# A change to a kernel

A Trainium2 kernel in Tile for eight cores. Each change is traced through the code before it is run; then its result is given, and at the end why.

## The inputs

From the reference program:

~~~python
kernel_name = 'mk_conv_attn_hybrid_d2_conv_nchw256_r4_436eb7'
~~~

The reference program's inputs, by name, type and shape, before any split over the cores:

~~~text
x: bfloat16 [16, 64, 16, 16]
L0_conv_W1: bfloat16 [64, 64]
L0_conv_b1: bfloat16 [64]
L0_conv_Wl: bfloat16 [9, 256, 128]
L0_conv_bl: bfloat16 [9, 128]
L0_conv_Wr: bfloat16 [9, 256, 128]
L0_conv_Wf: bfloat16 [128, 256]
L0_conv_bf: bfloat16 [256]
L0_conv_W2: bfloat16 [64, 64]
L0_conv_b2: bfloat16 [64]
L1_attn_W_in: bfloat16 [64, 256]
L1_attn_b_in: bfloat16 [256]
L1_attn_W_conv: bfloat16 [128, 128]
L1_attn_b_conv: bfloat16 [128]
L1_attn_A_log: bfloat16 [128, 16]
L1_attn_W_bc: bfloat16 [128, 32]
L1_attn_b_bc: bfloat16 [32]
L1_attn_W_dt: bfloat16 [128, 128]
L1_attn_b_dt: bfloat16 [128]
L1_attn_W_out: bfloat16 [128, 64]
L1_attn_b_out: bfloat16 [64]
L1_ffn_Wr: bfloat16 [64, 8]
L1_ffn_br: bfloat16 [8]
L1_ffn_ln_g: bfloat16 [8, 64]
L1_ffn_ln_b: bfloat16 [8, 64]
L1_ffn_W1: bfloat16 [8, 64, 256]
L1_ffn_b1: bfloat16 [8, 256]
L1_ffn_W2: bfloat16 [8, 256, 64]
L1_ffn_b2: bfloat16 [8, 64]
~~~

## The kernel

This version passes the check below.

~~~python
import contextlib
import ml_dtypes
import numpy as np
import concourse.bass as bass
import concourse.tile as tile
from concourse import mybir
F = mybir.ActivationFunctionType
A = mybir.AluOpType
BF = mybir.dt.bfloat16
F32 = mybir.dt.float32
EDGES = [("A", "B"), ("B", "A"), ("A", "C"), ("C", "A"), ("B", "C"), ("C", "B"), ("A", "A"), ("B", "B"), ("C", "C")]
NODES = {"A": (0, 32), "B": (32, 48), "C": (48, 64)}
TYPES = "ABC"
def input_shard_spec():
    return {"x": (("core_a", "core_b", "hbm"), None, None, None)}
def const_tables():
    eye = np.eye(128, dtype=np.float32)
    M = np.zeros((128, 134), np.float32)
    mask = np.zeros((128, 134), np.float32)
    ind9 = np.zeros((128, 128), np.float32)
    for b in range(2):
        M[np.arange(64), 64 * b + np.arange(64)] = 1
        mask[64 * b : 64 * b + 64, 64 * b : 64 * b + 64] = 1
        for ti, t in enumerate(TYPES):
            lo, hi = NODES[t]
            M[lo:hi, 128 + 2 * ti + b] = 1.0 / (hi - lo)
            mask[64 * b : 64 * b + 64, 128 + 2 * ti + b] = 1
            for i, e in enumerate(EDGES):
                if e[1] == t:
                    ind9[i, 64 * b + lo : 64 * b + hi] = 1
    pair = np.kron(np.eye(64), np.full((2, 2), 0.5)).astype(np.float32)
    bd = np.kron(np.eye(2), np.full((64, 64), 1.0 / 64)).astype(np.float32)
    bd0 = np.zeros((128, 128), np.float32)
    bd0[0:64] = 1.0 / 64
    cent = eye - bd
    Ez = np.zeros((128, 248), np.float32)
    Ez[np.arange(128), 120 + np.arange(128) // 16] = 1
    diag8 = np.tile(np.eye(8, dtype=np.float32).reshape(1, 64), (128, 1))
    S = np.zeros((128, 16, 8, 16), np.float32)
    for k in range(128):
        S[k, k // 8, k % 8, :] = 1
    b16 = lambda v: np.ascontiguousarray(v.reshape(128, -1).astype(ml_dtypes.bfloat16))
    raw = lambda v: np.ascontiguousarray(v).view(ml_dtypes.bfloat16)
    t1 = dict(pair=raw(pair), ident=b16(eye), M=b16(M), mask=b16(mask))
    t4 = dict(cent=b16(cent))
    t5 = dict(ind9=b16(ind9))
    t2 = dict(bd=b16(bd), bd0=b16(bd0), Ez=b16(Ez), diag8=b16(diag8))
    t3 = dict(S=b16(S))
    out = []
    for t in (t1, t2, t3, t4, t5):
        pos, cols = {}, 0
        for k, v in t.items():
            pos[k] = (cols, cols + v.shape[1])
            cols += v.shape[1]
        out.append((np.concatenate(list(t.values()), axis=1), pos))
    return out
def kernel(tc, ins, outs):
    nc = tc.nc
    out = outs[0]
    (c1v, c1p), (c2v, c2p), (c3v, c3p), (c4v, _), (c5v, _) = const_tables()
    with (
        tc.sbuf_pool(name="w", bufs=1) as wp,
        tc.sbuf_pool(name="s", bufs=2) as sp,
        tc.sbuf_pool(name="c", bufs=3) as cp,
        tc.sbuf_pool(name="a", bufs=12) as ap_,
        tc.psum_pool(name="big", bufs=3) as pbig,
        tc.psum_pool(name="mm", bufs=2) as pmm,
        tc.psum_pool(name="y", bufs=3) as py,
    ):
        def mm(dt=F32):
            return pmm.tile([128, 512], dt, name="mm")
        def big():
            return pbig.tile([128, 2, 256], F32, name="big")
        def W(shape, name, dt=BF):
            return wp.tile(shape, dt, name=name)
        ordered = contextlib.ExitStack()
        ordered.enter_context(tc.manual_schedule())
        q = nc.sync
        g = nc.gpsimd
        dup = lambda ap, n: ap.unsqueeze(0).broadcast_to([2, *n])
        half = lambda t: t[:]
        x = W([128, 256], "x")
        q.dma_start(out=x[:], in_=ins["x"][:].rearrange("b c h w -> (b c) (h w)"))
        c1 = W(list(c1v.shape), "c1")
        q.dma_start(out=c1[:], in_=nc.inline_tensor(c1v, "const_table_1")[:])
        w1d = W([128, 64], "w1d")
        q.dma_start(out=w1d[:], in_=dup(ins["L0_conv_W1"][:], [64, 64]))
        nc.scalar.preload_act_table_set("natural_log_exp_and_others")
        w1T = W([128, 129], "w1T")
        nc.vector.memset(w1T[64:128, :], 0.0)
        g.dma_start(out=w1T[0:64, 128:129], in_=ins["L0_conv_b1"][:].unsqueeze(1))
        wr = W([128, 9, 2, 128], "wr")
        for t in range(3):
            q.dma_start(out=wr[:, 3 * t : 3 * t + 3], in_=ins["L0_conv_Wr"][3 * t : 3 * t + 3].rearrange("i (p j) h -> p i j h", j=2))
        wl = W([128, 9, 2, 128], "wl")
        for t in range(3):
            q.dma_start(out=wl[:, 3 * t : 3 * t + 3], in_=ins["L0_conv_Wl"][3 * t : 3 * t + 3].rearrange("i (p j) h -> p i j h", j=2))
        w2bd = W([128, 128], "w2bd")
        nc.vector.memset(w2bd[:], 0.0)
        for b in range(2):
            r = slice(64 * b, 64 * b + 64)
            q.dma_start(out=w2bd[r, r], in_=ins["L0_conv_W2"][:])
        cent = W([128, 128], "cent")
        q.dma_start(out=cent[:], in_=nc.inline_tensor(c4v, "const_table_4")[:])
        cent = cent[:]
        wz = W([128, 512], "wz")
        nc.vector.memset(wz[:], 0.0)
        wf = W([128, 256], "wf")
        q.dma_start(out=wf[:], in_=ins["L0_conv_Wf"][:])
        bl = W([9, 128], "bl")
        g.dma_start(out=bl[:], in_=ins["L0_conv_bl"][:])
        ind9 = W([9, 128], "ind9")
        g.dma_start(out=ind9[:], in_=nc.inline_tensor(c5v[0:9], "const_table_5")[:])
        bfr = W([1, 256], "bfr")
        g.dma_start(out=bfr[:], in_=ins["L0_conv_bf"][:].unsqueeze(0))
        b2col = W([128, 1], "b2col")
        g.dma_start(out=b2col[:], in_=dup(ins["L0_conv_b2"][:].unsqueeze(1), [64, 1]))
        ones = W([1, 256], "ones")
        nc.vector.memset(ones[:], 1.0)
        epsb = W([128, 1], "epsb", F32)
        nc.vector.memset(epsb[:], 1e-5)
        vec = W([32, 128], "vec")
        nc.vector.memset(vec[:], 0.0)
        wfu = W([128, 2, 128], "wfu")
        nc.gpsimd.memset(wfu[:], 0.0)
        wing = W([128, 2, 128], "wing")
        nc.vector.memset(wing[:], 0.0)
        R = W([128, 2, 72], "R")
        nc.vector.memset(R[:], 0.0)
        win = W([128, 256], "win")
        q.dma_start(out=win[:], in_=dup(ins["L1_attn_W_in"][:], [64, 256]))
        wconv = W([128, 128], "wconv")
        q.dma_start(out=wconv[:], in_=ins["L1_attn_W_conv"][:])
        c2 = W(list(c2v.shape), "c2")
        q.dma_start(out=c2[:], in_=nc.inline_tensor(c2v, "const_table_2")[:])
        wdt = W([128, 128], "wdt")
        q.dma_start(out=wdt[:], in_=ins["L1_attn_W_dt"][:])
        wbc = W([128, 32], "wbc")
        q.dma_start(out=wbc[:], in_=ins["L1_attn_W_bc"][:])
        lgb = W([16, 64], "lgb")
        q.dma_start(out=lgb[0:8, :], in_=ins["L1_ffn_ln_g"][:])
        q.dma_start(out=lgb[8:16, :], in_=ins["L1_ffn_ln_b"][:])
        w1f = W([64, 8, 256], "w1f")
        q.dma_start(out=w1f[:], in_=ins["L1_ffn_W1"][:].rearrange("e d h -> d e h"))
        b1f = W([8, 256], "b1f")
        q.dma_start(out=b1f[:], in_=ins["L1_ffn_b1"][:])
        wrt = W([64, 8], "wrt")
        q.dma_start(out=wrt[:], in_=ins["L1_ffn_Wr"][:])
        brr = W([1, 8], "brr")
        q.dma_start(out=brr[:], in_=ins["L1_ffn_br"][:].unsqueeze(0))
        wout = W([128, 64], "wout")
        q.dma_start(out=wout[:], in_=ins["L1_attn_W_out"][:])
        woT = W([64, 129], "woT")
        q.dma_start(out=woT[:, 128:129], in_=ins["L1_attn_b_out"][:].unsqueeze(1))
        bo = W([1, 72], "bo")
        q.dma_start(out=bo[:, 0:64], in_=ins["L1_attn_b_out"][:].unsqueeze(0))
        c3 = W(list(c3v.shape), "c3")
        q.dma_start(out=c3[:], in_=nc.inline_tensor(c3v, "const_table_3")[:])
        w2f = W([128, 8, 2, 64], "w2f")
        q.dma_start(out=w2f[:], in_=ins["L1_ffn_W2"][:].rearrange("e (p j) d -> p e j d", j=2))
        b2f = W([8, 64], "b2f")
        q.dma_start(out=b2f[:], in_=ins["L1_ffn_b2"][:])
        g.dma_start(out=vec[0:16, :], in_=ins["L1_attn_A_log"][:].rearrange("(g c) n -> g (c n)", c=8))
        g.dma_start(out=vec[16:18, :], in_=ins["L1_attn_b_in"][:].rearrange("(a b) -> a b", a=2))
        g.dma_start(out=vec[18:19, :], in_=ins["L1_attn_b_conv"][:].unsqueeze(0))
        g.dma_start(out=vec[19:20, :], in_=ins["L1_attn_b_dt"][:].unsqueeze(0))
        g.dma_start(
            out=vec[20:22, :].rearrange("k (c n) -> k c n", n=16),
            in_=ins["L1_attn_b_bc"][:].rearrange("(k n) -> k n", k=2).unsqueeze(1).broadcast_to([2, 8, 16]),
        )
        part1 = lambda k: c1[:, c1p[k][0] : c1p[k][1]]
        part2 = lambda k: c2[:, c2p[k][0] : c2p[k][1]]
        pair = part1("pair").bitcast(F32)
        ident, M, mask = part1("ident"), part1("M"), part1("mask")
        bd, bd0, Ez, diag8 = (part2(k) for k in ("bd", "bd0", "Ez", "diag8"))
        S = c3[:].rearrange("p (g m) -> p g m", g=16)
        junk = py.tile([128, 512], F32, name="yp")
        def warm(n, cols=512):
            for _ in range(n):
                nc.tensor.matmul(junk[:, 0:cols], wz[:, 0:128], wz[:, 0:cols], start=True, stop=True)
        warm(5)
        warm(2, 256)
        warm(1, 128)
        st = W([128, 6], "st", F32)
        nc.vector.bn_stats(st[:], x[:])
        mv = W([128, 2], "mv", F32)
        nc.vector.bn_aggr(mv[:], st[:])
        nc.vector.scalar_tensor_tensor(mv[:, 1:2], mv[:, 0:1], mv[:, 0:1], mv[:, 1:2], A.mult, A.add)
        pw1 = mm(BF)
        pg = mm()
        nc.tensor.matmul(pg[:, 0:2], pair, mv[:], start=True, stop=True)
        nc.tensor.transpose(pw1[0:64, 0:128], w1d[:], ident)
        nc.scalar.copy(w1T[0:64, 0:128], pw1[0:64, 0:128])
        pxc = big()
        pxcv = pxc[:, 0, :]
        warm(2, 256)
        pw1b = big()
        nc.tensor.matmul(pw1b[:, 0, 0:134], w1T[:, 0:128], M, start=True, stop=True)
        pb1 = big()
        nc.tensor.matmul(pb1[0:1, 0, 0:134], w1T[:, 128:129], M, start=True, stop=True)
        po = py.tile([128, 512], F32, name="yp")
        warm(3, 256)
        gm = W([128, 2], "gm", F32)
        nc.vector.tensor_copy(gm[:], pg[:, 0:2])
        gv = W([128, 1], "gv", F32)
        nc.vector.scalar_tensor_tensor(gv[:], gm[:, 0:1], gm[:, 0:1], gm[:, 1:2], A.mult, A.subtract)
        gr = W([128, 1], "gr", F32)
        nc.scalar.activation(gr[:], gv[:], F.Ln, bias=epsb[:], scale=-1.0)
        nc.scalar.activation(gr[:], gr[:], F.Exp, scale=-0.5)
        w1bd = W([128, 134], "w1bd")
        nc.vector.tensor_mul(w1bd[:], pw1b[:, 0, 0:134], mask)
        b1row = W([1, 134], "b1row")
        nc.scalar.copy(b1row[:], pb1[0:1, 0, 0:134])
        xn = W([128, 256], "xn")
        nc.vector.tensor_scalar(xn[:], x[:], gm[:, 0:1], gr[:], A.subtract, A.mult)
        xv = xn[:].rearrange("p (f j) -> p j f", j=2)
        hf = W([128, 2, 134], "hf")
        phs = []
        for j in range(2):
            ph = mm()
            nc.tensor.matmul(ph[:, 0:134], xv[:, j, :], w1bd[:], start=True, stop=False)
            nc.tensor.matmul(ph[:, 0:134], ones[:, 0:128], b1row[:], start=False, stop=True)
            (nc.vector.tensor_copy if j == 0 else nc.scalar.copy)(hf[:, j, :], ph[:, 0:134])
        ov = po[:, 0:128].rearrange("p (b n) -> p b n", b=2)
        nc.tensor.matmul(po[:, 0:128], bl[:], ind9[:], start=True, stop=False)
        pf = big()
        nc.tensor.matmul(pf[:, 0, :], ones[:, 0:128], bfr[:], start=True, stop=False)
        for i, (src, dst) in enumerate(EDGES):
            lo, hi = NODES[dst]
            for j in range(2):
                nc.tensor.matmul(
                    ov[:, :, lo:hi], wr[:, i, j, :],
                    hf[:, j, 0:128].rearrange("p (b n) -> p b n", b=2)[:, :, lo:hi],
                    start=False, stop=False,
                )
        for i, (src, dst) in enumerate(EDGES):
            lo, hi = NODES[dst]
            m = 128 + 2 * TYPES.index(src)
            for j in range(2):
                nc.tensor.matmul(
                    ov[:, :, lo:hi], wl[:, i, j, :],
                    hf[:, j, m : m + 2].unsqueeze(2).broadcast_to([128, 2, hi - lo]),
                    start=False, stop=(i == 8 and j == 1),
                )
        pw2 = mm(BF)
        nc.tensor.transpose(pw2[:, 0:128], w2bd[:], ident)
        w2T = W([128, 128], "w2T")
        nc.vector.tensor_copy(w2T[:], pw2[:, 0:128])
        orl = W([128, 128], "orl")
        nc.scalar.activation(orl[:], po[:, 0:128], F.Relu, scale=1.0 / 3)
        pT2 = mm(BF)
        nc.tensor.transpose(pT2[:, 0:128], win[:, 0:128], ident)
        winT = W([128, 128], "winT")
        nc.vector.tensor_copy(winT[:], pT2[:, 0:128])
        nc.tensor.matmul(pf[:, 0, :], orl[:], wf[:], start=False, stop=True)
        pw2c = mm()
        nc.tensor.matmul(pw2c[:, 0:128], w2T[:], cent, start=True, stop=True)
        w2c = W([128, 128], "w2c")
        nc.scalar.copy(w2c[:], pw2c[:, 0:128])
        of = W([128, 256], "of")
        nc.vector.tensor_copy(of[:], pf[:, 0, :])
        b2bc = b2col[:, 0:1].broadcast_to([128, 256])
        nc.tensor.matmul(pxcv, cent, x[:], start=True, stop=False)
        nc.tensor.matmul(pxcv, cent, b2bc, start=False, stop=False)
        nc.tensor.matmul(pxcv, w2c[:], of[:], start=False, stop=True)
        pT = mm(BF)
        nc.tensor.transpose(pT[:, 0:32], vec[:], ident[0:32, 0:32])
        vt = W([128, 32], "vt", F32)
        binb = W([128, 1], "binb")
        nc.vector.tensor_copy(binb[:], pT[:, 16:17])
        nc.vector.tensor_copy(vt[:], pT[:, 0:32])
        pwf = mm()
        nc.tensor.matmul(pwf[:, 0:128], winT[:], wconv[:], start=True, stop=True)
        nc.tensor.matmul(pwf[:, 128:129], wconv[:], binb[:], start=True, stop=True)
        for b in range(2):
            r = slice(64 * b, 64 * b + 64)
            nc.vector.tensor_copy(wfu[r, b, :], pwf[r, 0:128])
            nc.gpsimd.tensor_copy(wing[r, b, :], win[r, 128:256])
        sq = W([128, 256], "sq")
        nc.scalar.activation(sq[:], pxcv, F.Square)
        aneg = W([128, 16], "aneg", F32)
        nc.scalar.activation(aneg[:], vt[:, 0:16], F.Exp)
        xcb = W([128, 256], "xcb")
        nc.vector.tensor_copy(xcb[:], pxcv)
        bfu = W([128, 2], "bfu", F32)
        nc.vector.tensor_add(bfu[:, 0:1], pwf[:, 128:129], vt[:, 18:19])
        nc.vector.tensor_scalar(bfu[:, 1:2], bfu[:, 0:1], -1.0, None, A.mult)
        warm(1)
        pvv = big()
        nc.tensor.matmul(pvv[:, 0, :], bd0, sq[:], start=True, stop=True)
        warm(2)
        pz0 = big()
        nc.tensor.matmul(pz0[:, 0, :], wfu[:, 0, :], xcb[:], start=True, stop=True)
        lr = W([128, 2, 256], "lr", F32)
        nc.scalar.activation(lr[:, 0, :], pvv[:, 0, :], F.Ln, bias=epsb[:])
        nc.scalar.activation(lr[:, 0, :], lr[:, 0, :], F.Exp, scale=-0.5)
        nc.tensor.matmul(pvv[:, 1, :], bd, sq[:], start=True, stop=True)
        tch = W([128, 256], "tch")
        pt = py.tile([128, 512], F32, name="yp")
        nc.tensor.matmul(pt[:, 0:256], ident, x[:], start=True, stop=False)
        nc.tensor.matmul(pt[:, 0:256], ident, b2bc, start=False, stop=False)
        nc.tensor.matmul(pt[:, 0:256], w2bd[:], of[:], start=False, stop=True)
        warm(2)
        xl = W([128, 256], "xl")
        wbr = W([128, 2, 8, 16], "wbr")
        nc.gpsimd.tensor_copy(wbr[:], wbc[:].rearrange("p (k n) -> p k n", k=2).unsqueeze(2).broadcast_to([128, 2, 8, 16]))
        w1a = W([128, 8, 256], "w1a")
        nc.gpsimd.memset(w1a[64:128], 0.0)
        xas = [W([128, 256], f"xa{b}") for b in range(2)]
        for b in range(2):
            nc.gpsimd.memset(xas[b][64:128, :], 0.0)
            nc.gpsimd.memset(xas[b][64:65, :], 1.0)
        nvt = W([128, 32], "nvt", F32)
        xc = W([128, 2, 256], "xc")
        dt = W([128, 2, 256], "dt")
        u = W([128, 2, 256], "u")
        gate = W([128, 2, 256], "gate")
        bcs = [[W([128, 256], f"bc{b}{k}") for k in range(2)] for b in range(2)]
        uss = [W([128, 16, 256], f"us{b}") for b in range(2)]
        wo = W([128, 72], "wo")
        brb = W([128, 8], "brb", F32)
        lgbT = W([64, 16], "lgbT", F32)
        b30 = W([128, 1], "b30", F32)
        def sigmoid(src, nbias, shape, name):
            e = sp.tile(shape, F32, name=name)
            nc.scalar.activation(e[:], src, F.Exp, bias=nbias, scale=-1.0)
            nc.scalar.activation(e[:], e[:], F.Ln, bias=1.0)
            nc.scalar.activation(e[:], e[:], F.Exp, scale=-1.0)
            return e
        def front_a(b):
            if b == 0:
                z = W([128, 256], "z0", F32)
                nc.vector.tensor_mul(z[:], pz0[:, 0, :], lr[:, 0, :])
            else:
                pz = big()
                nc.tensor.matmul(pz[:, 0, :], wfu[:, b, :], xl[:], start=True, stop=True)
                z = pz[:, 0, :]
            e = sigmoid(z[:] if b == 0 else z, bfu[:, 1:2], [128, 256], "sg")
            yield
            nc.vector.scalar_tensor_tensor(xc[:, b, :], z[:] if b == 0 else z, bfu[:, 0:1], e[:], A.add, A.mult)
        def front_b(b):
            pdt, pbc = big(), big()
            nc.tensor.matmul(pdt[:, 0, :], wdt[:], xc[:, b, :], start=True, stop=True)
            if b == 0:
                pdt2 = py.tile([128, 512], F32, name="yp")
                nc.tensor.matmul(pdt2[:, 0:256], wdt[:], xc[:, b, :], start=True, stop=True)
            for k in range(2):
                nc.tensor.matmul(pbc[:, k, :], wbr[:, k].rearrange("p c n -> p (c n)"), xc[:, b, :], start=True, stop=True)
            e2 = sp.tile([128, 256], F32, name="sp")
            nc.scalar.activation(e2[:], pdt[:, 0, :], F.Exp, bias=vt[:, 19:20])
            nc.scalar.activation(e2[:], e2[:], F.Ln, bias=1.0)
            m30 = sp.tile([128, 256], F32, name="m30")
            if b == 0:
                for k in range(2):
                    nc.scalar.activation(bcs[b][k][:], pbc[:, k, :], F.Identity, bias=vt[:, 20 + k : 21 + k])
                nc.scalar.copy(tch[:], pt[:, 0:256])
                nc.vector.tensor_scalar(m30[:], pdt2[:, 0:256], vt[:, 19:20], 30.0, A.add, A.max)
                nc.vector.memset(dt[:, b, 0:1], 1e30)
                nc.vector.tensor_tensor(dt[:, b, 1:256], e2[:, 1:256], m30[:, 1:256], A.min)
                nc.vector.scalar_tensor_tensor(u[:, b, 0:1], e2[:, 0:1], m30[:, 0:1], xc[:, b, 0:1], A.min, A.mult)
                nc.vector.tensor_mul(u[:, b, 1:256], dt[:, b, 1:256], xc[:, b, 1:256])
            else:
                nc.scalar.activation(m30[:], pdt[:, 0, :], F.Relu, bias=b30[:])
                for k in range(2):
                    nc.scalar.activation(bcs[b][k][:], pbc[:, k, :], F.Identity, bias=vt[:, 20 + k : 21 + k])
                yield
                nc.vector.scalar_tensor_tensor(dt[:, b, :], m30[:], 30.0, e2[:], A.add, A.min)
                yield
                nc.vector.tensor_mul(u[:, b, :], dt[:, b, :], xc[:, b, :])
            for gi in range(4 if b == 0 else 0, 16):
                nc.sync.dma_start(out=uss[b][:, gi, :], in_=u[8 * gi : 8 * gi + 8, b, :].unsqueeze(1).broadcast_to([8, 16, 256]))
            if b == 1:
                yield
                nc.vector.memset(dt[:, b, 0:1], 1e30)
        def gates_a():
            pgt = big()
            for b in range(2):
                nc.tensor.matmul(pgt[:, b, :], wing[:, b, :], xl[:], start=True, stop=True)
            e = sigmoid(pgt[:], nvt[:, 17:18], [128, 2, 256], "sgg")
            yield
            nc.vector.scalar_tensor_tensor(gate[:], pgt[:], vt[:, 17:18], e[:], A.add, A.mult)
        def prep_a():
            pl = mm(BF)
            nc.tensor.transpose(pl[0:64, 0:16], lgb[:], ident[0:16, 0:16])
            nc.vector.tensor_scalar(lgbT[:, 0:8], pl[0:64, 0:8], (1.0 + 1e-5) ** -0.5, None, A.mult)
            nc.vector.tensor_copy(lgbT[:, 8:16], pl[0:64, 8:16])
            nc.vector.tensor_scalar(nvt[:], vt[:], -1.0, None, A.mult)
            nc.vector.tensor_scalar(aneg[:], aneg[:], -1.0, None, A.mult)
            nc.vector.tensor_scalar(b30[:], vt[:, 19:20], -30.0, None, A.add)
        def prep_w1(es):
            for e in es:
                nc.vector.tensor_scalar(w1a[0:64, e, :], w1f[:, e, :], lgbT[:, e : e + 1], None, A.mult)
        def prep_b():
            zb = W([64, 8, 8], "zb")
            nc.gpsimd.tensor_mul(zb[:], diag8[0:64, :].rearrange("p (e k) -> p e k", e=8), lgbT[:, 8:16].unsqueeze(2).broadcast_to([64, 8, 8]))
            pr = mm()
            c64 = cent[0:64, 0:64]
            nc.tensor.matmul(pr[0:64, 0:8], c64, wrt[:], start=True, stop=True)
            nc.tensor.matmul(pr[64:128, 0:8], c64, wrt[:], start=True, stop=True)
            nc.tensor.matmul(pr[:, 8:16], ones[:, 0:128], brr[:], start=True, stop=True)
            pwT = mm(BF)
            nc.tensor.transpose(pwT[0:64, 0:128], wout[:], ident)
            nc.scalar.copy(R[0:64, 0, 64:72], pr[0:64, 0:8])
            nc.scalar.copy(R[64:128, 1, 64:72], pr[64:128, 0:8])
            nc.scalar.copy(brb[:], pr[:, 8:16])
            nc.scalar.copy(woT[:, 0:128], pwT[0:64, 0:128])
            yield
            pbb = mm()
            nc.tensor.matmul(pbb[0:8, 0:256], ident[0:8, 0:8], b1f[:], start=True, stop=False)
            for e in range(8):
                nc.tensor.matmul(pbb[0:8, 0:256], zb[:, e, :], w1f[:, e, :], start=False, stop=(e == 7))
            b1e = W([8, 256], "b1e")
            nc.scalar.copy(b1e[:], pbb[0:8, 0:256])
            nc.sync.dma_start(out=w1a[64:65, :, :], in_=b1e[:])
            yield
            pwo = mm()
            nc.tensor.matmul(pwo[:, 0:8], woT[:, 0:128], R[0:64, 0, 64:72], start=True, stop=True)
            nc.tensor.matmul(pwo[0:1, 8:16], woT[:, 128:129], R[0:64, 0, 64:72], start=True, stop=True)
            nc.scalar.copy(wo[:, 64:72], pwo[:, 0:8])
            nc.scalar.copy(bo[:, 64:72], pwo[0:1, 8:16])
            yield
        mines = [W([128, 256], f"mine{b}") for b in range(2)]
        nc.gpsimd.tensor_copy(R[0:64, 0, 0:64], ident[0:64, 0:64])
        nc.gpsimd.tensor_copy(R[64:128, 1, 0:64], ident[64:128, 64:128])
        nc.gpsimd.tensor_copy(wo[:, 0:64], wout[:])
        yps, a_, bb_ = {}, {}, {}
        fl = lambda t: t[:].rearrange("p k t -> p (k t)")
        four = lambda t: fl(t).rearrange("p (g t) -> p g t", g=4)
        POOL_BB = (3, 6, 8, 12, 14)
        a1 = W([128, 2, 16, 128], "a1", F32)
        h1 = W([128, 16, 128], "h1")
        tss = [slice(128 * i, 128 * i + 128) for i in range(2)]
        def split(s):
            return (s - 8) // 4, 4 * (s % 4)
        def decay(s):
            b, c = divmod(s, 8)
            pa = big()
            for k in (0, 1, 0, 1) if s > 1 else (0, 1):
                nc.tensor.matmul(pa[:, k, :], S[:, 2 * c + k, :], dt[:, b, :], start=True, stop=True)
            if b == 0:
                a_[s] = ap_.tile([128, 2, 256], F32, name="a")
            for k in range(2):
                gi = 2 * c + k
                sc = aneg[:, gi : gi + 1]
                if b == 0:
                    nc.scalar.activation(a_[s][:, k, :], pa[:, k, :], F.Exp, scale=sc)
                else:
                    nc.scalar.activation(a1[:, :, gi, :], pa[:, k, :].rearrange("p (h t) -> p h t", h=2), F.Exp, scale=sc)
        def drive(s):
            b, c = divmod(s, 8)
            bb = cp.tile([128, 2, 256], BF, name="bb", bufs=6)
            eng = nc.gpsimd if s in POOL_BB else nc.vector
            if s < 2:
                brep = bcs[b][0][:].unsqueeze(1).broadcast_to([128, 2, 256])
                pu = mm()[:].rearrange("p (k t) -> p k t", k=2)
                for k in range(2):
                    nc.tensor.matmul(pu[:, k, :], S[:, 2 * c + k, :], u[:, b, :], start=True, stop=True)
                for k in (0, 1) if s == 0 else (slice(0, 2),):
                    nc.vector.tensor_mul(bb[:, k], pu[:, k], brep[:, k])
            elif b == 0:
                brep = bcs[b][0][:].unsqueeze(1).broadcast_to([128, 2, 256])
                eng.tensor_mul(bb[:], uss[b][:, 2 * c : 2 * c + 2, :], brep)
            else:
                h, g0 = split(s)
                brep = bcs[b][0][:, tss[h]].unsqueeze(1).broadcast_to([128, 4, 128])
                eng.tensor_mul(four(bb), uss[b][:, g0 : g0 + 4, tss[h]], brep)
            bb_[s] = bb
        hs = {}
        def scan(s):
            bb = fl(bb_.pop(s))
            op = nc.vector.tensor_tensor_scan
            if s < 8:
                h = cp.tile([128, 2, 256], BF, name="h")
                a = fl(a_.pop(s))
                for r in (slice(0, 256), slice(256, 512)) if s == 0 else (slice(0, 512),):
                    op(fl(h)[:, r], a[:, r], bb[:, r], 0.0, A.mult, A.add)
                hs[s] = h[:]
                return
            half, g0 = split(s)
            if half == 0:
                h = h1[:, g0 : g0 + 4, :]
                op(h.rearrange("p g t -> p (g t)"), a1[:, 0, g0 : g0 + 4, :].rearrange("p g t -> p (g t)"), bb, 0.0, A.mult, A.add)
                hs[s] = h
            else:
                h = cp.tile([128, 2, 256], BF, name="h")
                for k in range(4):
                    op(fl(h)[:, tss4[k]], a1[:, 1, g0 + k, :], bb[:, tss4[k]], h1[:, g0 + k, 127:128], A.mult, A.add)
                hs[s] = four(h)
        tss4 = [slice(128 * i, 128 * i + 128) for i in range(4)]
        hcs = {}
        def read(s):
            b, c = divmod(s, 8)
            hc = cp.tile([128, 2, 256], BF, name="hc", bufs=6)
            eng = nc.vector if s == 15 else nc.gpsimd
            if b == 0:
                eng.tensor_mul(hc[:], hs.pop(s), bcs[b][1][:].unsqueeze(1).broadcast_to([128, 2, 256]))
            else:
                h, g0 = split(s)
                eng.tensor_mul(four(hc), hs.pop(s), bcs[b][1][:, tss[h]].unsqueeze(1).broadcast_to([128, 4, 128]))
            hcs[s] = hc
        def gather(s):
            hc = hcs.pop(s)
            if s < 8:
                key, g0, n, w = 0, 2 * s, 2, 256
                src = hc[:]
            else:
                h, g0 = split(s)
                key, n, w, src = 1 + h, 4, 128, four(hc)
            if g0 == 0:
                yps[key] = py.tile([128, 512], F32, name="yp")
            for k in range(n):
                gi = g0 + k
                nc.tensor.matmul(yps[key][:, 0:w], Ez[:, 120 - 8 * gi : 248 - 8 * gi], src[:, k, :], start=(gi == 0), stop=(gi == 15))
        eps = 1e-5
        eps2 = W([128, 1], "eps2", F32)
        nc.gpsimd.memset(eps2[:], eps * eps / (1.0 + eps))
        mh = W([128, 2], "mh", F32)
        nc.gpsimd.memset(mh[:], -0.5)
        epk = W([128, 2], "epk", F32)
        nc.gpsimd.memset(epk[:, 0:1], eps * eps / (1.0 + eps))
        nc.gpsimd.memset(epk[:, 1:2], eps)
        def warm2(n):
            for _ in range(n):
                t = big()
                nc.tensor.matmul(t[:].rearrange("p k t -> p (k t)"), wz[:, 0:128], wz[:], start=True, stop=True)
        b8 = lambda t: t.unsqueeze(2).broadcast_to([128, 2, 8])
        class Ffn:
            def __init__(self, b):
                self.b, self.r = b, slice(64 * b, 64 * b + 64)
                self.phs, self.hes, self.pyes, self.pes = {}, {}, {}, {}
            def head(self):
                self.p2 = mm()[:, 0:144].rearrange("p (i d) -> p i d", i=2)
                for i in range(2):
                    nc.tensor.matmul(self.p2[:, i, :], tch[:, tss[i]], R[:, self.b, :], start=(i == 0), stop=False)
                    nc.tensor.matmul(self.p2[:, i, :], ones[:, 0:128], bo[:], start=False, stop=False)
            def tokens(self):
                yg = sp.tile([128, 256], BF, name="yg")
                nc.vector.tensor_mul(yg[:], yps[self.b][:, 0:256], gate[:, self.b, :])
                for i in range(2):
                    nc.tensor.matmul(self.p2[:, i, :], yg[:, tss[i]], wo[:], start=False, stop=(i == 1))
            def stats(self):
                s6 = sp.tile([128, 2, 6], F32, name="s6")
                self.mv2 = sp.tile([128, 2, 2], F32, name="mv2")
                for i in range(2):
                    nc.vector.bn_stats(s6[:, i, :], self.p2[:, i, 0:64])
                for i in range(2):
                    nc.vector.bn_aggr(self.mv2[:, i, :], s6[:, i, :])
                self.rs = sp.tile([128, 2, 2], F32, name="rs")
                var = self.mv2[:, :, 1]
                if self.b == 0:
                    nc.scalar.activation(self.rs[:, 0, :], var, F.Ln, bias=eps2[:])
                    nc.scalar.activation(self.rs[:, 1, :], var, F.Ln, bias=epsb[:])
                    nc.scalar.activation(self.rs[:], self.rs[:], F.Exp, scale=-0.5)
                    nc.scalar.preload_act_table_set("gelu_and_others")
                else:
                    vv = sp.tile([128, 2, 2], F32, name="vv")
                    nc.vector.tensor_tensor(vv[:], var.unsqueeze(1).broadcast_to([128, 2, 2]), epk[:].unsqueeze(2).broadcast_to([128, 2, 2]), A.add)
                    for k in range(2):
                        nc.gpsimd.tensor_tensor(self.rs[:, k, :], vv[:, k, :], mh[:], A.pow)
            def norm(self):
                xt = sp.tile([128, 2, 64], BF, name="xt")
                px = pbig.tile([128, 1024], BF, name="big")
                mv2, rs, p2 = self.mv2, self.rs, self.p2
                xa = xas[self.b]
                if self.b == 0:
                    nmr = sp.tile([128, 2], F32, name="nmr")
                    nc.vector.scalar_tensor_tensor(nmr[:], mv2[:, :, 0], -1.0, rs[:, 0, :], A.mult, A.mult)
                for i in range(2):
                    if self.b == 0:
                        nc.scalar.activation(xt[:, i, :], p2[:, i, 0:64], F.Identity, bias=nmr[:, i : i + 1], scale=rs[:, 0, i : i + 1])
                    else:
                        nc.vector.tensor_scalar(xt[:, i, :], p2[:, i, 0:64], mv2[:, i, 0:1], rs[:, 0, i : i + 1], A.subtract, A.mult)
                    nc.tensor.transpose(px[0:64, tss[i]], xt[:, i, :], ident)
                self.tb = sp.tile([128, 2, 64], BF, name="tb")
                nc.scalar.copy(self.tb[:], p2[:, :, 0:64])
                if self.b == 0:
                    nc.scalar.copy(xa[0:64, :], px[0:64, 0:256])
                else:
                    nc.vector.tensor_copy(xa[0:64, :], px[0:64, 0:256])
            def route(self):
                self.lg = sp.tile([128, 2, 8], F32, name="lg")
                self.m8 = sp.tile([128, 2, 8], F32, name="m8")
                for i in range(2):
                    nc.vector.scalar_tensor_tensor(self.lg[:, i, :], self.p2[:, i, 64:72], self.rs[:, 1, i : i + 1], brb[:], A.mult, A.add)
                for i in range(2):
                    nc.vector.max(self.m8[:, i, :], self.lg[:, i, :])
                self.df = sp.tile([128, 2], F32, name="df")
                nc.vector.tensor_sub(self.df[:], self.m8[:, :, 0], self.m8[:, :, 1])
                self.wt = sp.tile([128, 2, 8], F32, name="wt")
                self.wa = sp.tile([128, 2, 8], F32, name="wa")
                nc.vector.tensor_tensor(self.wa[:], self.lg[:], b8(self.m8[:, :, 1]), A.is_ge)
                nc.vector.tensor_tensor(self.wt[:], self.lg[:], b8(self.m8[:, :, 0]), A.is_ge)
            def tanh(self):
                self.th = sp.tile([128, 2], F32, name="th")
                nc.scalar.activation(self.th[:], self.df[:], F.Tanh, scale=0.5)
            def w2(self):
                self.w2s = sp.tile([128, 2], F32, name="w2s")
                nc.scalar.activation(self.w2s[:], self.th[:], F.Copy, bias=0.5, scale=-0.5)
            def weights(self):
                wt, wa = self.wt, self.wa
                self.wtb = wtb = sp.tile([128, 2, 8], BF, name="wtb")
                self.wT = sp.tile([8, 256], BF, name="wT")
                nc.vector.tensor_mul(wa[:], wa[:], b8(self.w2s[:]))
                nc.vector.tensor_mul(wt[:], wt[:], b8(self.th[:]))
                nc.vector.tensor_add(wtb[:], wt[:], wa[:])
                nc.vector.tensor_add(wt[:], wt[:], wa[:])
            def weights_t(self):
                pwt = pbig.tile([128, 1024], BF, name="big") if self.b == 0 else pmm.tile([128, 1024], BF, name="mm")
                for i in range(2):
                    nc.tensor.transpose(pwt[0:8, tss[i]], self.wtb[:, i, :], ident)
                (nc.scalar.copy if self.b == 0 else nc.vector.tensor_copy)(self.wT[:], pwt[0:8, 0:256])
            def hidden(self, e):
                self.phs[e] = big()
                for j in (0, 1, 0, 1) if self.b == 0 and e < 4 else (0, 1):
                    nc.tensor.matmul(self.phs[e][:, j, :], w1a[:, e, :].rearrange("p (f j) -> p j f", j=2)[:, j, :], xas[self.b][:], start=True, stop=True)
            def residual(self):
                self.pfin = mm()
                for i in range(2):
                    nc.tensor.matmul(self.pfin[self.r, tss[i]], self.tb[:, i, :], ident, start=(i == 0), stop=False)
            def gelu(self, e):
                self.hes[e] = cp.tile([128, 2, 256], BF, name="he", bufs=6)
                nc.scalar.activation(self.hes[e][:], self.phs.pop(e)[:], F.Gelu)
            def down(self, es, k):
                y = self.pyes[k] = py.tile([128, 2, 2, 64], F32, name="yp")
                for n, e in enumerate(es):
                    he = self.hes.pop(e)
                    for i in range(2):
                        for j in range(2):
                            nc.tensor.matmul(y[:, i, n, :], he[:, j, tss[i]], w2f[:, e, j, :], start=(n == 0 and i == 0 and j == 0), stop=(e == es[-1] and i == 1 and j == 1))
                    yield
            def weigh(self, es, k):
                n, e = len(es), es[0]
                self.pes[k] = cp.tile([128, 2, 2, 64], BF, name="pe", bufs=5)
                nc.vector.tensor_mul(self.pes[k][:, :, 0:n, :], self.pyes.pop(k)[:, :, 0:n, :], self.wt[:, :, e : e + n].unsqueeze(3).broadcast_to([128, 2, n, 64]))
            def total(self, es, k, last=False):
                pe = self.pes.pop(k)
                for i in range(2):
                    for m in range(len(es)):
                        nc.tensor.matmul(self.pfin[self.r, tss[i]], pe[:, i, m, :], ident, start=False, stop=(last and i == 1 and m == len(es) - 1))
            def bias(self):
                nc.tensor.matmul(self.pfin[self.r, 0:256], b2f[:], self.wT[:], start=False, stop=False)
            def done(self):
                (nc.vector.tensor_copy if self.b == 0 else nc.scalar.copy)(mines[self.b][self.r, :], self.pfin[self.r, 0:256])
        class Half:
            def __init__(self, h):
                self.h, self.t = h, tss[h]
                self.phs, self.hes, self.pyes, self.pes = {}, {}, {}, {}
            def tokens(self):
                if self.h == 0:
                    sh["p2"] = mm()
                p2 = self.p2 = sh["p2"][:, 72 * self.h : 72 * self.h + 72]
                nc.tensor.matmul(p2, tch[:, self.t], R[:, 1, :], start=True, stop=False)
                nc.tensor.matmul(p2, ones[:, 0:128], bo[:], start=False, stop=False)
                yg = sp.tile([128, 128], BF, name="ygh")
                nc.vector.tensor_mul(yg[:], yps[1 + self.h][:, 0:128], gate[:, 1, self.t])
                nc.tensor.matmul(p2, yg[:], wo[:], start=False, stop=True)
            def stats(self):
                s6 = sp.tile([128, 6], F32, name="s6h")
                self.mv2 = sp.tile([128, 2], F32, name="mv2h")
                nc.vector.bn_stats(s6[:], self.p2[:, 0:64])
                nc.vector.bn_aggr(self.mv2[:], s6[:])
                self.rs = sp.tile([128, 2], F32, name="rsh")
                vv = sp.tile([128, 2], F32, name="vvh")
                nc.vector.tensor_tensor(vv[:], self.mv2[:, 1:2].broadcast_to([128, 2]), epk[:], A.add)
                nc.gpsimd.tensor_tensor(self.rs[:], vv[:], mh[:], A.pow)
            def norm(self):
                xt = sp.tile([128, 64], BF, name="xth")
                px = pbig.tile([128, 1024], BF, name="big")
                nc.vector.tensor_scalar(xt[:], self.p2[:, 0:64], self.mv2[:, 0:1], self.rs[:, 0:1], A.subtract, A.mult)
                nc.tensor.transpose(px[0:64, 0:128], xt[:], ident)
                (nc.scalar.copy if self.h == 0 else nc.vector.tensor_copy)(xas[1][0:64, self.t], px[0:64, 0:128])
            def keep(self):
                self.tb = sp.tile([128, 64], BF, name="tbh")
                nc.scalar.copy(self.tb[:], self.p2[:, 0:64])
            def route(self):
                lg = sp.tile([128, 8], F32, name="lgh")
                m8 = sp.tile([128, 8], F32, name="m8h")
                nc.vector.scalar_tensor_tensor(lg[:], self.p2[:, 64:72], self.rs[:, 1:2], brb[:], A.mult, A.add)
                nc.vector.max(m8[:], lg[:])
                self.df = sp.tile([128, 1], F32, name="dfh")
                nc.vector.tensor_sub(self.df[:], m8[:, 0:1], m8[:, 1:2])
                self.wt = sp.tile([128, 8], F32, name="wth")
                self.wa = sp.tile([128, 8], F32, name="wah")
                nc.vector.tensor_scalar(self.wa[:], lg[:], m8[:, 1:2], None, A.is_ge)
                nc.vector.tensor_scalar(self.wt[:], lg[:], m8[:, 0:1], None, A.is_ge)
            def tanh(self):
                self.th = sp.tile([128, 1], F32, name="thh")
                nc.scalar.activation(self.th[:], self.df[:], F.Tanh, scale=0.5)
            def weights(self):
                w2s = sp.tile([128, 1], F32, name="w2h")
                nc.vector.tensor_scalar(w2s[:], self.th[:], -0.5, 0.5, A.mult, A.add)
                nc.vector.tensor_scalar(self.wa[:], self.wa[:], w2s[:], None, A.mult)
                nc.vector.scalar_tensor_tensor(self.wt[:], self.wt[:], self.th[:], self.wa[:], A.mult, A.add)
                self.wtb = sp.tile([128, 8], BF, name="wtbh")
                nc.vector.tensor_copy(self.wtb[:], self.wt[:])
            def hidden(self, p):
                t = self.phs[p] = big()
                for n in range(2):
                    for j in range(2):
                        nc.tensor.matmul(t[:, n, tss[j]], w1a[:, 2 * p + n, :].rearrange("p (f j) -> p j f", j=2)[:, j, :], xas[1][:, self.t], start=True, stop=True)
            def gelu(self, p):
                self.hes[p] = cp.tile([128, 2, 256], BF, name="he", bufs=6)
                nc.scalar.activation(self.hes[p][:], self.phs.pop(p)[:], F.Gelu)
            def down(self, ps, p):
                if p == ps[0]:
                    self.pyes[ps] = py.tile([128, 8, 64], F32, name="yp")
                y, he = self.pyes[ps], self.hes.pop(p)
                for n in range(2):
                    for j in range(2):
                        nc.tensor.matmul(y[:, 2 * (p - ps[0]) + n, :], he[:, n, tss[j]], w2f[:, 2 * p + n, j, :], start=(p == ps[0] and n == 0 and j == 0), stop=(p == ps[-1] and n == 1 and j == 1))
            def weigh(self, ps):
                n, e = 2 * len(ps), 2 * ps[0]
                self.pes[ps] = cp.tile([128, 4, 64], BF, name="peh", bufs=5)
                nc.vector.tensor_mul(self.pes[ps][:, 0:n, :], self.pyes.pop(ps)[:, 0:n, :], self.wt[:, e : e + n].unsqueeze(2).broadcast_to([128, n, 64]))
            def residual(self):
                if self.h == 0:
                    sh["pfin"] = mm()
                nc.tensor.matmul(sh["pfin"][64:128, self.t], self.tb[:], ident, start=(self.h == 0), stop=False)
            def total(self, ps, last=False):
                pe = self.pes.pop(ps)
                n = 2 * len(ps)
                for m in range(n):
                    nc.tensor.matmul(sh["pfin"][64:128, self.t], pe[:, m, :], ident, start=False, stop=(last and m == n - 1))
        sh = {}
        def bias1(halves):
            pwt = pmm.tile([128, 1024], BF, name="mm")
            for f in halves:
                nc.tensor.transpose(pwt[0:8, f.t], f.wtb[:], ident)
            wT = sp.tile([8, 256], BF, name="wT")
            nc.vector.tensor_copy(wT[:], pwt[0:8, 0:256])
            nc.tensor.matmul(sh["pfin"][64:128, 0:256], b2f[:], wT[:], start=False, stop=False)
        def finish(gn):
            for _ in gn:
                pass
        fa = [front_a(0), front_a(1)]
        fb = [front_b(0), front_b(1)]
        ga, pb = gates_a(), prep_b()
        next(fa[0])
        prep_a()
        nc.scalar.activation(lr[:, 1, :], pvv[:, 1, :], F.Ln, bias=epsb[:])
        nc.scalar.activation(lr[:, 1, :], lr[:, 1, :], F.Exp, scale=-0.5)
        nc.gpsimd.tensor_mul(xl[:], xcb[:], lr[:, 1, :])
        next(pb)
        warm(4)
        prep_w1(range(0, 3))
        finish(fa[0])
        prep_w1(range(3, 8))
        finish(fb[0])
        warm(2)
        decay(0)
        drive(0)
        decay(1)
        next(fa[1])
        warm(2)
        scan(0)
        drive(1)
        decay(2)
        f0, fh = Ffn(0), [Half(0), Half(1)]
        p, q_ = fh
        def fill(s):
            if s == 0:
                next(pb)
                decay(3)
                next(pb)
            elif s == 1:
                finish(fa[1])
                decay(4)
            elif s == 2:
                next(fb[1])
                decay(5)
            elif s == 3:
                decay(6)
                next(fb[1])
            elif s == 4:
                finish(fb[1])
                decay(7)
                next(ga)
            elif s == 5:
                decay(8)
            elif s == 6:
                decay(9)
                decay(10)
                finish(ga)
            elif s in (7, 8):
                decay(2 * s - 3)
                decay(2 * s - 2)
            elif s == 9:
                decay(15)
                f0.head()
                f0.tokens()
            elif s == 10:
                f0.route()
                warm2(6)
                f0.norm()
                f0.hidden(0)
                f0.hidden(1)
                f0.residual()
                f0.gelu(0)
                f0.tanh()
                f0.w2()
                f0.hidden(2)
            elif s == 11:
                f0.gelu(1)
                f0.hidden(3)
                d0 = f0.down((0, 1), 0)
                next(d0)
                next(d0)
                f0.gelu(2)
                f0.hidden(4)
                f0.gelu(3)
                f0.hidden(5)
            elif s == 12:
                d0 = f0.down((2, 3), 1)
                next(d0)
                next(d0)
                f0.gelu(4)
                f0.hidden(6)
                f0.gelu(5)
                f0.hidden(7)
                f0.gelu(6)
                f0.gelu(7)
        for s in range(16):
            if s:
                if s in (9, 10, 11):
                    drive(s)
                if 2 < s + 1 < 16 and s + 1 not in POOL_BB and s + 1 not in (9, 10, 11):
                    drive(s + 1)
                if s == 4:
                    next(fb[1])
                if s == 10:
                    f0.stats()
                if s == 15:
                    p.stats()
                scan(s)
            else:
                drive(2)
            if s + 2 in POOL_BB:
                drive(s + 2)
            read(s)
            if s == 14:
                p.tokens()
            if s >= 9:
                gather(s - 2)
            fill(s)
            if 2 <= s < 9:
                gather(s - 2)
            if s == 9:
                warm2(2)
        gather(14)
        gather(15)
        f0.weights()
        pairs = [(0, 1), (2, 3), (4, 5), (6, 7)]
        p.norm()
        p.keep()
        q_.tokens()
        p.hidden(0)
        p.hidden(1)
        p.gelu(0)
        f0.weigh(pairs[0], 0)
        f0.weights_t()
        p.gelu(1)
        finish(f0.down(pairs[2], 2))
        q_.stats()
        f0.total(pairs[0], 0)
        p.hidden(2)
        p.gelu(2)
        p.route()
        p.tanh()
        q_.norm()
        p.hidden(3)
        p.gelu(3)
        q_.hidden(0)
        q_.keep()
        f0.weigh(pairs[1], 1)
        finish(f0.down(pairs[3], 3))
        f0.total(pairs[1], 1)
        f0.bias()
        q_.hidden(1)
        q_.gelu(0)
        f0.weigh(pairs[2], 2)
        q_.route()
        q_.tanh()
        f0.weigh(pairs[3], 3)
        f0.total(pairs[2], 2)
        q_.hidden(2)
        q_.gelu(1)
        p.weights()
        q_.weights()
        f0.total(pairs[3], 3, True)
        f0.done()
        L, H, H2, H3 = (0, 1), (2, 3), (2,), (3,)
        p.residual()
        p.down(L, 0)
        p.down(L, 1)
        q_.residual()
        q_.hidden(3)
        q_.gelu(2)
        p.weigh(L)
        p.down(H, 2)
        p.down(H, 3)
        bias1(fh)
        q_.gelu(3)
        p.weigh(H)
        p.total(L)
        q_.down(L, 0)
        q_.down(L, 1)
        p.total(H)
        q_.weigh(L)
        q_.down(H2, 2)
        q_.total(L)
        q_.weigh(H2)
        q_.down(H3, 3)
        q_.total(H2)
        q_.weigh(H3)
        q_.total(H3, True)
        nc.scalar.copy(mines[1][64:128, :], sh["pfin"][64:128, 0:256])
        ordered.close()
        every = [W([128, 8, 256], f"every{b}") for b in range(2)]
        ov = out[:].rearrange("(r b) c h w -> b c r (h w)", r=8)
        for b in range(2):
            r = slice(64 * b, 64 * b + 64)
            with tc.collective(replica_groups=[list(range(8))], shared_outs=[every[b][r]], sems=1) as cc:
                (recv,) = cc.sems
                inc = cc.remote_dma_broadcast_einops(every[b][r], mines[b][r, :], remote_sem=recv, repeat="R p f -> S p R f")
                cc.wait_inc(recv, inc, acquire=[every[b][r]])
            nc.sync.dma_start(out=ov[b], in_=every[b][r])
~~~

## The check

Each version is built for the chip and then run in the instruction-level simulator with its race detector on. The run must end, and the outputs must be finite and agree with the reference within bounds. A version can fail by a data race, a semaphore race, a deadlock, NaN or inf, wrong values, a read of memory that it has not written, or a refusal by the build. The simulator fills memory that was never written with NaN and refuses most reads of bytes that still belong to an earlier tile. Tile gives a tile its slot at its first write; tiles of one tag take their slots in the order in which the code first writes them, while other ready work may be reordered; a deadlock over slots is found when the kernel is built. The race detector takes semaphore waits and drains, with what follows from them, as order. Queue order serves between TensorE's matmuls and transposes, except in the row-tile case below; on another engine it does not order a compute instruction's write after an earlier compute instruction's read, whatever the distance. It also counts as data races, when nothing orders them, two engines on one PSUM bank and 32-partition quadrant, reads included; two matmuls from different row tiles of one tiling mode into one bank and quadrant; and two Pool instructions in which different Q7 cores both read or both write the same 16 partitions, the cores being counted from each operand's start partition. A wait on an engine's compute instruction covers its earlier compute instructions. Most reads of SBUF or PSUM bytes last written under another tensor's name are refused, padding included.

## Change 1, to the kernel above

~~~diff
--- before.py
+++ after.py
@@ -426,9 +426,11 @@
         yps, a_, bb_ = {}, {}, {}
         fl = lambda t: t[:].rearrange("p k t -> p (k t)")
         four = lambda t: fl(t).rearrange("p (g t) -> p g t", g=4)
-        POOL_BB = (3, 6, 8, 12, 14)
+        POOL_BB = (3, 6, 8, 11, 14)
         a1 = W([128, 2, 16, 128], "a1", F32)
         h1 = W([128, 16, 128], "h1")
+        a0 = W([128, 16], "a0", F32)
+        cy = W([128, 16], "cy", F32)
         tss = [slice(128 * i, 128 * i + 128) for i in range(2)]
         def split(s):
             return (s - 8) // 4, 4 * (s % 4)
@@ -477,16 +479,19 @@
                 hs[s] = h[:]
                 return
             half, g0 = split(s)
-            if half == 0:
-                h = h1[:, g0 : g0 + 4, :]
-                op(h.rearrange("p g t -> p (g t)"), a1[:, 0, g0 : g0 + 4, :].rearrange("p g t -> p (g t)"), bb, 0.0, A.mult, A.add)
-                hs[s] = h
-            else:
-                h = cp.tile([128, 2, 256], BF, name="h")
-                for k in range(4):
-                    op(fl(h)[:, tss4[k]], a1[:, 1, g0 + k, :], bb[:, tss4[k]], h1[:, g0 + k, 127:128], A.mult, A.add)
-                hs[s] = four(h)
-        tss4 = [slice(128 * i, 128 * i + 128) for i in range(4)]
+            h = h1[:, g0 : g0 + 4, :] if half == 0 else four(cp.tile([128, 2, 256], BF, name="h"))
+            op(h.rearrange("p g t -> p (g t)"), a1[:, half, g0 : g0 + 4, :].rearrange("p g t -> p (g t)"), bb, 0.0, A.mult, A.add)
+            hs[s] = h
+        def carry_a():
+            nc.gpsimd.tensor_copy(a0[:], a1[:, 1, :, 0])
+            nc.gpsimd.memset(a1[:, 1, :, 0], 0.0)
+        def carry_b(s):
+            h, g0 = split(s)
+            nc.vector.tensor_mul(cy[:, g0 : g0 + 4], a0[:, g0 : g0 + 4], h1[:, g0 : g0 + 4, 127])
+        def carry_c(s):
+            h, g0 = split(s)
+            c0 = four(bb_[s])[:, :, 0]
+            nc.vector.tensor_add(c0, c0, cy[:, g0 : g0 + 4])
         hcs = {}
         def read(s):
             b, c = divmod(s, 8)
@@ -788,7 +793,7 @@
                 decay(15)
                 f0.head()
                 f0.tokens()
-            elif s == 10:
+            elif s == 11:
                 f0.route()
                 warm2(6)
                 f0.norm()
@@ -799,7 +804,7 @@
                 f0.tanh()
                 f0.w2()
                 f0.hidden(2)
-            elif s == 11:
+            elif s == 12:
                 f0.gelu(1)
                 f0.hidden(3)
                 d0 = f0.down((0, 1), 0)
@@ -809,7 +814,7 @@
                 f0.hidden(4)
                 f0.gelu(3)
                 f0.hidden(5)
-            elif s == 12:
+            elif s == 13:
                 d0 = f0.down((2, 3), 1)
                 next(d0)
                 next(d0)
@@ -819,22 +824,31 @@
                 f0.hidden(7)
                 f0.gelu(6)
                 f0.gelu(7)
+        ahead = {8: (12,), 9: (9, 13), 10: (10,), 12: (15,)}
         for s in range(16):
+            if 0 < s < 8 and 2 < s + 1 < 8 and s + 1 not in POOL_BB:
+                drive(s + 1)
+            for k in ahead.get(s, ()):
+                drive(k)
+            if s == 0:
+                drive(2)
+            elif s == 4:
+                next(fb[1])
+            elif s == 10:
+                carry_a()
+            elif 12 <= s:
+                carry_c(s)
+                if s == 12:
+                    carry_b(15)
+            if s == 15:
+                p.stats()
             if s:
-                if s in (9, 10, 11):
-                    drive(s)
-                if 2 < s + 1 < 16 and s + 1 not in POOL_BB and s + 1 not in (9, 10, 11):
-                    drive(s + 1)
-                if s == 4:
-                    next(fb[1])
-                if s == 10:
-                    f0.stats()
-                if s == 15:
-                    p.stats()
                 scan(s)
-            else:
-                drive(2)
-            if s + 2 in POOL_BB:
+            if 8 <= s < 11:
+                carry_b(s + 4)
+            if s == 10:
+                f0.stats()
+            if s + 2 in POOL_BB and s != 9:
                 drive(s + 2)
             read(s)
             if s == 14:
@@ -846,6 +860,8 @@
                 gather(s - 2)
             if s == 9:
                 warm2(2)
+            if s == 9:
+                drive(11)
         gather(14)
         gather(15)
         f0.weights()
~~~

### Trace

1. The diff, hunk by hunk.
 - `POOL_BB` exchanges 12 for 11; two new one-slot SBUF tiles appear, `a0` and `cy`, each [128, 16] F32.
 - `scan` for s >= 8 becomes one 512-column scan for both halves; the second half no longer takes `h1[..., 127:128]` as initial value, and `tss4` goes away. New `carry_a`, `carry_b`, `carry_c` touch `a0`, `a1[:, 1, :, 0]`, `cy`, `h1`, `bb_`.
 - `fill` moves three batches of `f0` work one trip later: 10, 11, 12 become 11, 12, 13 (tags "mm", "big", "yp", "he").
 - The main loop gets `ahead`, new places for `drive`, the carry calls, and moved `stats` calls.
 - `drive(11)` is issued at the end of trip 9.

2. Does the drive order cover each s once, before its scan? By hand: 0 and 1 come before the loop; trip 0 gives 2, trip 1 gives 3, trip 3 gives 4, trip 4 gives 5 and 6, trip 6 gives 7 and 8. Trip 8 gives 12, trip 9 gives 9, 13 and lastly 11, trip 10 gives 10, trip 12 gives 15 and then 14. For s=9 the line `if s + 2 in POOL_BB and s != 9` suppresses the early 11, so 11 is driven once. Every `bb_.pop(s)` finds its entry.

3. Can the six "bb" slots deadlock? After trip 9, tiles 12, 13 and 11 are live. Trip 10 adds 10, making four. In trip 12, 12, 13 and 15 are live; scan(12) releases 12, and then 14 is written. In allocation order, 15 (index 14) follows the tile six earlier, 8, which was scanned in trip 8. The tile six before 14 is 12, scanned just ahead of it. The count never passes six.

4. Do early drives have inputs? `drive(12)` in trip 8 reads `uss[1][:, 0:4, tss[1]]` and `bcs[1][0][:, tss[1]]`. Generator `fb[1]` writes the `bcs` entries in trip 2 and starts the `uss[1]` DMAs in `finish(fb[1])`, in fill(4). Tile supplies the waits for those loads. Both are written before trip 8.

5. Is the decay table complete when `carry_a` runs in trip 10? decay(8) is in fill(5), 9 and 10 in fill(6), 11 and 12 in fill(7), 13 and 14 in fill(8), 15 in fill(9). Thus all sixteen `a1[:, 1, gi, :]` rows are written by ScalarE before `nc.gpsimd.tensor_copy(a0[:], a1[:, 1, :, 0])`. Copy and memset are SBUF-only Pool instructions over all 128 partitions, so each Q7 core keeps its own 16 partitions. No PSUM operand reaches GpSimd. The copy comes before the memset in program order on the same bytes, for which Tile tracks the dependence.

6. Who writes `a0` before its first read? The only writer is `carry_a`, called at `elif s == 10: carry_a()`. The readers are `carry_b` calls, and the loop has `if 8 <= s < 11: carry_b(s + 4)`.
 - Trip 8: `carry_b(12)`; split(12) = (1, 0), so g0 = 0. It issues `nc.vector.tensor_mul(cy[:, 0:4], a0[:, 0:4], h1[:, 0:4, 127])`. `h1[:, 0:4]` comes from scan(8) just above, but nothing has yet written `a0`.
 - Trip 9: `carry_b(13)` has g0 = 4 and reads `a0[:, 4:8]`, likewise unwritten.
 - Trip 10: `carry_a()` runs before scan(10), then `carry_b(14)` reads `a0[:, 8:12]`, now written.
 - Trip 12: `carry_b(15)` reads `a0[:, 12:16]`, written.
 Could some earlier line fill `a0`? `a0 = W([128, 16], "a0", F32)` only names the tile; no memset follows, and no other line names `a0`. Could the scheduler move `carry_a` ahead of `carry_b(12)`? The body is under `tc.manual_schedule()`, and in program order the later write is a write after a read, so its dependence points the wrong way. The first eight columns are read before any write of the tile, on every schedule.

7. What follows from that read? `cy[:, 0:4]` and `cy[:, 4:8]` would be built from never-written bytes, and `carry_c(12)` and `carry_c(13)` would add them to column 0 of each group. That would spread through the scans into the outputs, but the read itself comes earlier and is already refused by the check.

8. The rest of the scan change. With the memset, the decay at position 0 of each half-1 group is zero, so the group boundary drops the preceding group's state; half 0 had this already through `dt[..., 0:1] = 1e30`. `cy` in F32 added into a BF `bb` view is SBUF elementwise work on VectorE, which the Trainium skill's Vector engine page admits at any stride in 1x mode. scan(12..15) comes after `carry_c(s)`, so this part is coherent apart from step 6.

9. Do the moved `f0` batches upset PSUM slots? On "yp": `yps[1]` starts in trip 10, `pyes[0]` in fill(12), `pyes[1]` in fill(13), and `yps[2]` in trip 14 after `p.tokens()`, the last read of `yps[1]`. The order of first writes is unchanged, and three slots hold. On "mm": `f0.p2` starts in fill(9), `pfin` in fill(11), and `sh["p2"]` in trip 14, after the last `f0.p2` readers in fill(11). Two slots hold. On "he": gelu 0 to 3, down (0, 1), gelu 4 and 5, down (2, 3), gelu 6 and 7 follow the old sequence. No cycle of slots is seen.

10. Weighing. Slot orders, drive coverage and the Pool operands close. The fault that remains is certain: `carry_b(12)` in trip 8 and `carry_b(13)` in trip 9 read `a0` two trips and one trip before `carry_a` first writes it. It could surface as NaN further on or as a complaint while building, but the first event is a read of never-written memory. The forecast is that failure.

Verdict before the run: it reads memory that it has not written, or goes out of bounds (chance of passing: 3 in 100).

### Result

The version read memory that it had not written, or went out of bounds.

~~~text
concourse.bass_interp.WorkerFailure: Worker process crashed during simulation: 1 (exit code 1), 2 (exit code 1), 3 (exit code 1), 4 (exit code 1), 5 (exit code 1), 6 (exit code 1), 7 (exit code 1), 8 (exit code 1)
Worker 1 raised RuntimeError: Attempt to read data for sbuf tensor a0_387 (id: 88) accessed memory that's uninitialized
(The other workers' errors are in this exception's `raised`, and on stderr.)
~~~

## Trying a fix

Step 6 of the trace found this fault: the refused tensor `a0_387` is the tile `a0`, which `carry_b(12)` in trip 8 already reads. The two early calls have to wait for `carry_a()` in trip 10, since its input is complete only after `decay(15)` in trip 9.

~~~diff
--- before.py
+++ after.py
@@ -845,6 +845,7 @@
             if s:
                 scan(s)
-            if 8 <= s < 11:
-                carry_b(s + 4)
+            if s == 10:
+                for k in (12, 13, 14):
+                    carry_b(k)
             if s == 10:
                 f0.stats()
~~~

All three moved calls now follow `carry_a()` and scans 8 to 10, so `a0` and their `h1` columns are written; `carry_b(15)` in trip 12 follows scan 11. Each `carry_c` still comes later. No tile or slot order changes. The remaining risk is a fault that the first read hid, in the unexercised half-1 scans or the strided Pool memset; by hand their arithmetic agrees with the old initial value. Chance of passing: 89 in 100.

The patched version passed the check.

The pass confirms that no unwritten bytes of `a0` are read any more; the patched version was not run on a chip. The patch cures the order, giving up the early multiplies for 12 and 13 in trips 8 and 9. Calling `carry_a()` right after `fill(9)` would allow these from trip 9. The forecast's "All three moved calls" is wrong: two moved, since `carry_b(14)` already ran in trip 10 after scan(10).

## Why change 1 failed

The rule that decides the case, that a read of never-written memory is refused, is in the stated check. Before the change, `scan` took `h1[:, g0 + k, 127:128]` as its initial value, and no saved copy stood between.

A chip would be harmed (not run): stale SBUF contents would be multiplied by `h1[..., 127]`, and `carry_c` would add them into the second half's drive.

The trace in hindsight. The forecast was right, and step 6 decided it.

Two supporting steps slip, 4 and 9. In step 4, "Generator `fb[1]` writes the `bcs` entries in trip 2" holds by `next(fb[1])` in fill(2). Its next clause is false: the `uss[1]` DMAs start at the loop's own `next(fb[1])` under `elif s == 4`, before scan(4), and `finish(fb[1])` in fill(4) only runs the memset of `dt[:, b, 0:1]`. They are still issued before trip 8.

Step 9 gives the "he" order wrongly. The code issues gelu 0 and 1, down (0, 1), gelu 2 and 3, down (2, 3), then gelu 4 to 7; that this is the old sequence is true.

The patched version bears out the conclusions on slots and Pool operands, since it passed with them unchanged.

To carry over. When one step, such as a scan's carry, is split into helpers called from different loop trips, list for each new tile the trip of its first write and of every read, with the helper's index arithmetic worked out.
